# A change to a kernel

A Trainium2 kernel in raw Bass for eight cores. Each change is traced through the code before it is run; then its result is given, and at the end why.

## The inputs

From the reference program:

~~~python
kernel_name = 'mk_hybrid_d2_jaxref_1024_d737d4'
~~~

The reference program's inputs, by name, type and shape, before any split over the cores:

~~~text
L0_attn_a_x: float32 [8, 2048, 1024]
L0_attn_a_W_qkv: float32 [3072, 1024]
L0_attn_a_W_out: float32 [1024, 1024]
L0_attn_a_b_out: float32 [1024]
L0_attn_b_W_q: float32 [1024, 1024]
L0_attn_b_W_k: float32 [1024, 1024]
L0_attn_b_W_v: float32 [1024, 1024]
L0_attn_b_W_o: float32 [1024, 1024]
L0_attn_b_k_lod1: float32 [64, 2048]
L0_attn_b_v_lod1: float32 [64, 2048]
L0_attn_b_k_lod2: float32 [64, 2048]
L0_attn_b_v_lod2: float32 [64, 2048]
L0_ffn_w12: float32 [8, 2048, 1024]
L0_ffn_w3: float32 [8, 1024, 1024]
L0_ffn_shared_w1: float32 [4096, 1024]
L0_ffn_shared_w2: float32 [4096, 1024]
L0_ffn_shared_w3: float32 [1024, 4096]
L0_ffn_router_w: float32 [8, 1024]
L0_ffn_expert_bias: float32 [8]
L1_attn_a_W_DQ: float32 [1024, 32]
L1_attn_a_b_DQ: float32 [32]
L1_attn_a_W_UQ: float32 [32, 1024]
L1_attn_a_b_UQ: float32 [1024]
L1_attn_a_W_DKV: float32 [1024, 32]
L1_attn_a_b_DKV: float32 [32]
L1_attn_a_W_UK: float32 [32, 1024]
L1_attn_a_b_UK: float32 [1024]
L1_attn_a_W_UV: float32 [32, 1024]
L1_attn_a_b_UV: float32 [1024]
L1_attn_a_W_QR: float32 [32, 256]
L1_attn_a_b_QR: float32 [256]
L1_attn_a_W_KR: float32 [1024, 32]
L1_attn_a_b_KR: float32 [32]
L1_attn_a_W_O: float32 [1024, 1024]
L1_attn_a_b_O: float32 [1024]
L1_attn_b_Wq_w: float32 [1024, 1024]
L1_attn_b_Wq_b: float32 [1024]
L1_attn_b_Wk_w: float32 [1024, 1024]
L1_attn_b_Wk_b: float32 [1024]
L1_attn_b_Wv_w: float32 [1024, 1024]
L1_attn_b_Wv_b: float32 [1024]
L1_attn_b_Wo_w: float32 [1024, 1024]
L1_attn_b_Wo_b: float32 [1024]
L1_ffn_ln_gamma: float32 [1024]
L1_ffn_ln_beta: float32 [1024]
L1_ffn_mu: float32 [1024, 16, 16]
L1_ffn_scale: float32 [1]
L1_ffn_w1: float32 [16, 1024, 256]
L1_ffn_b1: float32 [16, 256]
L1_ffn_w2: float32 [16, 256, 1024]
L1_ffn_b2: float32 [16, 1024]
~~~

## The kernel

This version passes the check below. Parts that the changes do not touch are left out, as marked.

~~~python
import numpy as np
import ml_dtypes
from contextlib import ExitStack, contextmanager
import concourse.bass as bass
import concourse.mybir as mybir
from concourse.bass_utils import run_bass_kernel_spmd
F32 = mybir.dt.float32
BF16 = mybir.dt.bfloat16
AF = mybir.ActivationFunctionType
ALU = mybir.AluOpType
AX = mybir.AxisListType
BF = ml_dtypes.bfloat16
D = 1024
N = 2048
NT = N // 128
DC = D // 128
# ... lines 17 to 145 left out
class P:
# ... lines 147 to 155 left out
    def sem(self, name):
# ... lines 157 to 160 left out
    def put(self, eng, fn, inc, wait):
        w = []
        for it in wait:
            if it is None:
                continue
            self.sem(it[0])
            if self.passed[eng].get(it[0], 0) >= it[1]:
                continue
            self.passed[eng][it[0]] = it[1]
            w = [x for x in w if x[0] != it[0]] + [it]
        tok = None
        if inc:
            self.sem(inc)
            self.cnt[inc] += 16 if inc.startswith("D") else 1
            tok = (inc, self.cnt[inc])
        self.q[eng].append((fn, inc, w))
        return tok
    def mm(self, fn, wait=(), inc=True):
        return self.put("tensor", fn, "pe" if inc else None, wait)
    def ve(self, fn, wait=()):
        return self.put("vector", fn, "dve", wait)
    def sc(self, fn, wait=()):
        return self.put("scalar", fn, "act", wait)
    def po(self, fn, wait=()):
        return self.put("gpsimd", fn, "gp", wait)
    def _emit(self, eng, fn, inc, wait):
# ... lines 187 to 192 left out
        return self.put(eng, fn, inc, w + list(wait or []))
    def t(self, fn, wait=None):
        return self._emit("tensor", fn, "pe", wait)
    def v(self, fn, wait=None):
        return self._emit("vector", fn, "dve", wait)
    def s(self, fn, wait=None):
        return self._emit("scalar", fn, "act", wait)
    def g(self, fn, wait=None):
        return self._emit("gpsimd", fn, "gp", wait)
    def dma(self, fn, wait=None, q="sync", sem=None):
        return self._emit(q, fn, sem or ("Dsy" if q == "sync" else "Dgp"), wait)
# ... lines 204 to 207 left out
    def mmgroup(self, entries):
        last = None
        nn = len(entries)
        for i, (fn, w) in enumerate(entries):
            last = self.t(lambda e, fn=fn, i=i: fn(e, i == 0, i == nn - 1), wait=w)
        return last
    def group(self, fns, wait=()):
        nn = len(fns)
        tok = None
        for i, fn in enumerate(fns):
            tok = self.mm(lambda e, fn=fn, i=i: fn(e, i == 0, i == nn - 1),
                          wait if i == 0 else (), inc=(i == nn - 1))
        return tok
    def bar(self, engines=("tensor", "vector", "scalar", "gpsimd")):
        waits = [(s, cc) for s, cc in self.cnt.items() if cc > 0]
        for en in engines:
            self.put(en, None, None, waits)
# ... lines 225 to 228 left out
    def flush(self, blk):
        for en in ENGINES:
# ... lines 231 to 233 left out
            def runner(e, items=items):
                for fn, inc, waits in items:
                    ahead = waits if fn is None else waits[:-1]
# ... lines 237 to 258 left out
def _sbt(nc, name, shape, dt):
    _UNIQ[0] += 1
    return nc.sbuf_tensor(f"{name}_{_UNIQ[0]}", shape, dt)
# ... lines 262 to 264 left out
def make_ctx(nc, es, p, W, io_names):
    c = Ctx()
    c.nc, c.es, c.p, c.W = nc, es, p, W
    c.hbm = {}
    for name, arr in W.items():
        dt = BF16 if arr.dtype == BF else F32
        c.hbm[name] = nc.dram_tensor(name, list(arr.shape), dt, kind="ExternalInput").ap()
    for name, shape, kind in io_names:
        c.hbm[name] = nc.dram_tensor(name, shape, F32, kind=kind).ap()
    sb = lambda nm, sh, dt=F32: es.enter_context(_sbt(nc, "S_" + nm, sh, dt))
    c.sb = sb
    c.xT = [sb(f"xT{i}", [128, N]) for i in range(DC)]
    c.yT = [sb(f"yT{i}", [128, N], BF16) for i in range(DC)]
    c.ident = sb("ident", [128, 128], BF16)
    c.ones_col_bf = sb("ones_col_bf", [128, 1], BF16)
    c.ones_row_bf = sb("ones_row_bf", [1, 128], BF16)
    c.ones_bf = sb("ones_bf", [128, 128], BF16)
# ... lines 282 to 285 left out
    c.epscol = sb("epscol", [128, 1])
    return c
def load_consts(c):
# ... lines 289 to 293 left out
    for nm, dst in (("ident_bf", c.ident), ("ones_col_bf", c.ones_col_bf),
                    ("ones_row_bf", c.ones_row_bf)):
        tok = p.dma(lambda e, nm=nm, dst=dst: e.dma_start(out=dst[:], in_=c.hbm[nm]))
    p.dwait(tok)
    p.barall()
class Bank:
    def __init__(self, ap):
        self.ap = ap
        self.free = []
def ln_bufs(c, E, double=False):
    L = Ctx()
    L.xb = [E(_sbt(c.nc, f"nxb{i}", [128, 512], BF16)) for i in range(4)]
# ... lines 306 to 385 stand in the diff
    for h in range(2):
        tok = c.p.put("gpsimd", lambda e, h=h: e.dma_start(
            out=dst[:, 4 * h:4 * h + 4, :], in_=src[:, 4 * h:4 * h + 4, col0:col0 + cols]),
            sem, wait)
    return tok
def emit_attn(c, cfg):
    p, nc = c.p, c.nc
    causal = cfg["causal"]
    scale = cfg["scale"]
    with scope(c) as ses:
        E = ses.enter_context
# ... lines 397 to 408 left out
        bank = [Bank(ps[:, 512 * i:512 * (i + 1)]) for i in range(8)]
# ... lines 410 to 416 left out
        w_t = {}
        def load_qk(pr, wait=()):
# ... lines 419 to 423 left out
        for j, nm in enumerate(("bq_col", "bk_col", "bout_col")):
# ... lines 425 to 429 left out
        ytok = {}
# ... lines 431 to 433 left out
        proj_banks = [bank[i] for i in (0, 1, 2, 3)]
        def nxt(banks):
            rot[0] += 1
            return banks[rot[0] % len(banks)]
# ... lines 438 to 452 left out
        def qk_block(pr, j, nb, b, wait=()):
            sl = slice(512 * nb, 512 * (nb + 1))
            w = wqk[pr % 2][j]
            for i in range(DC):
                tok = p.mm(lambda e, i=i: e.matmul(
                    b.ap, w[:, i, :], c.yT[i][:, sl], start=(i == 0), stop=(i == DC - 1)),
                    b.free + [ytok[nb][-1], w_t[pr][j]] if i == 0 else (), inc=(i == DC - 1))
                if i < DC - 1:
                    yield
            dst = qa[pr] if j == 0 else kt_[pr % 2]
            s = scale if j == 0 else 1.0
            if cfg.get("bq_col"):
                ev = p.ve(lambda e: e.tensor_scalar(
                    dst[:, sl], b.ap, bcols[:, 8 * j + pr:8 * j + pr + 1], s,
                    ALU.add, ALU.mult), [tok] + b_t + list(wait))
            else:
                ev = p.ve(lambda e: e.tensor_scalar_mul(dst[:, sl], b.ap, s),
                          [tok] + list(wait))
            b.free = [ev]
            qk_t[(pr, j, nb)] = ev
            qk_t[(pr, "mm")] = tok
            yield
# ... lines 475 to 477 left out
        def norm_bound(pr, banks):
            mx = []
            for j in range(2):
                for nb in range(4):
                    sl = slice(512 * nb, 512 * (nb + 1))
                    src = qa[pr] if j == 0 else kt_[pr % 2]
                    sq = p.ve(lambda e, src=src, sl=sl: e.tensor_mul(
# ... lines 485 to 492 left out
            m1 = p.ve(lambda e: e.tensor_reduce(nb_t[:, 0:1], nb_mx[:, 0:4], AX.X, ALU.max), [m])
            m2 = p.ve(lambda e: e.tensor_reduce(nb_t[:, 1:2], nb_mx[:, 4:8], AX.X, ALU.max), [m])
            m3 = p.ve(lambda e: e.tensor_mul(nb_t[:, 2:3], nb_t[:, 0:1], nb_t[:, 1:2]), [m2])
            l1 = p.sc(lambda e: e.activation(nb_t[:, 3:4], nb_t[:, 2:3], AF.Ln), [m3])
            l2 = p.sc(lambda e: e.activation(nb_t[:, 4:5], nb_t[:, 3:4], AF.Exp, scale=0.5),
                      [l1])
            nb_tok[pr] = p.ve(lambda e: e.tensor_scalar(
                nbias[pr % 2][:], nb_t[:, 4:5], -1.0, -2.0, ALU.mult, ALU.add),
                [l2, exp_last.get(pr - 2)])
            yield
        with scope(c) as les:
            L = ln_bufs(c, les.enter_context)
            if cfg.get("bv_row"):
# ... lines 506 to 524 stand in the diff
                    for i in range(DC):
                        sl = slice(512 * nb, 512 * (nb + 1))
                        L.done.append(p.po(lambda e, i=i, sl=sl: e.tensor_add(
                            c.xT[i][:, sl], c.xT[i][:, sl], c.yT[i][:, sl]),
                            [ytok[nb][i]]))
# ... lines 530 to 532 left out
        pt = [E(_sbt(nc, f"apt{i}", [128, 2, 512], BF16)) for i in range(3)]
# ... lines 534 to 541 left out
        for _ in norm_bound(0, fb):
# ... lines 543 to 574 left out
        for pr in range(8):
# ... lines 576 to 662 left out
    c.ytok = dt("mytok", [N, 1024], BF16)
# ... lines 664 to 667 left out
def moe_cast(c, n, wait=()):
    for _ in range(n):
# ... lines 670 to 673 left out
        rows = slice(128 * e8, 128 * e8 + 128)
        c.mw_t = c.p.put("gpsimd", lambda e, u=u, rows=rows: e.dma_start(
            out=c.mw[u][rows, :], in_=c.hbm["moe_u"][u, rows, :]), "Dmc", wait)
def emit_moe(c):
# ... lines 678 to 680 left out
    with scope(c) as ses:
        E = ses.enter_context
# ... lines 683 to 695 left out
        bank = [Bank(ps[:, 512 * i:512 * (i + 1)]) for i in range(8)]
        rot = [0]
        def nxt(banks):
            rot[0] += 1
            return banks[rot[0] % len(banks)]
        s12_t, s3_t = {}, {}
        def load_s12(k, wait=()):
            if k < 32:
                s12_t[k] = p.put("gpsimd", lambda e: e.dma_start(
                    out=sw12[k % 3][:], in_=c.hbm["moe_sw12_p"][k]), f"Dms{k % 3}", wait)
        def load_s3(u, wait=()):
            if u < 8:
                s3_t[u] = p.put("gpsimd", lambda e: e.dma_start(
                    out=sw3[u % 2][:], in_=c.hbm["moe_sw3_p"][u]), f"Dmt{u % 2}", wait)
# ... lines 710 to 715 left out
        for nm, dst in (("m_ltri", tri), ("m_idf", idf), ("m_tokid", tokid)):
            cst = p.put("sync", lambda e, nm=nm, dst=dst: e.dma_start(
                out=dst[:], in_=c.hbm[nm]), "Dmq", ())
        with scope(c) as les:
# ... lines 720 to 725 left out
            sc, sl_, m8, gt, eq, pre, mk, pm, i0, i1, cum, tot = (
# ... lines 727 to 729 left out
            ne, nt8, st = f32("mne", [8]), f32("mnt", [8]), f32("mst", [8])
# ... lines 731 to 735 left out
            for nm, dst in (("m_iota", iot), ("m_thr", thr16), ("m_pcol", pcol)):
                cst = p.put("sync", lambda e, nm=nm, dst=dst: e.dma_start(
                    out=dst[:], in_=c.hbm[nm]), "Dmq", ())
            zt = p.po(lambda e: e.memset(zero[:], 0.0))
            z_t = p.put("sync", lambda e: e.dma_start(
                out=c.slots.rearrange("(p i) two -> p (i two)", p=128), in_=zero[:]),
                "Dmz", [zt])
# ... lines 743 to 758 stand in the diff
                    b = nxt(bank[0:3])
                    tv = b.ap.bitcast(BF16)
                    w = list(b.free)
                    for i in range(DC):
                        mm = p.mm(lambda e, i=i, nt=nt, tv=tv: e.transpose(
# ... lines 764 to 775 left out
            V = lambda fn, w=(): p.ve(fn, w)
# ... lines 777 to 1044 left out
        for _ in range(26):
# ... lines 1046 to 1056 left out
        for _ in sh:
            pass
        p.barall()
def emit_l0b(c):
    p, nc = c.p, c.nc
    SC = 1.0 / 8.0
    with scope(c) as ses:
        E = ses.enter_context
# ... lines 1065 to 1081 left out
        bank = [Bank(ps[:, 512 * i:512 * (i + 1)]) for i in range(8)]
# ... lines 1083 to 1088 left out
        w_t = {}
        wv_t = {}
        def load_qk(pr, wait=()):
            w_t[pr] = [p.put("gpsimd", lambda e, j=j, k=k: e.dma_start(
                out=wqk[pr % 2][j], in_=c.hbm[f"l0b_w{k}_p"][pr]), f"Dw{k}{pr % 2}", wait)
                for j, k in enumerate("qk")]
        def load_v(g, wait=()):
            wv_t[g] = p.put("gpsimd", lambda e: e.dma_start(
                out=wv[g % 2], in_=c.hbm["l0b_wv_p"][g]), f"Dwv{g % 2}", wait)
# ... lines 1098 to 1107 left out
        ytok = {}
        rot = [0]
        def nxt(banks):
            rot[0] += 1
            return banks[rot[0] % len(banks)]
# ... lines 1113 to 1120 left out
        def v_tile(g, nt, b):
# ... lines 1122 to 1128 left out
            ev = p.sc(lambda e: e.activation(vt[g % 2][:, nt, :], b.ap[:, 0:256], AF.Copy),
                      [tok, av_last.get(2 * g - 3)])
            b.free = [ev]
            v_t[g] = ev
            v_mm[g] = tok
# ... lines 1134 to 1147 stand in the diff
            p.put("gpsimd", lambda e: e.dma_start(out=cos2, in_=c.hbm["rope_cos2"]), "Dl0",
                  ln_done + [spill_t])
            rope_t = p.put("gpsimd", lambda e: e.dma_start(out=sin2, in_=c.hbm["rope_sin2"]),
                           "Dl0", ())
            kl_t = p.put("gpsimd", lambda e: e.dma_start(out=kl2, in_=c.hbm["l0b_klod1gT2"]),
                         "Dl1", ())
        pt = [E(_sbt(nc, f"bpt{i}", [128, 2, 512], BF16)) for i in range(3)]
# ... lines 1155 to 1159 left out
        t1 = E(_sbt(nc, "bt1", [128, 512], F32))
# ... lines 1161 to 1167 left out
        def qk_block(pr, j, nb):
            sl = slice(512 * nb, 512 * (nb + 1))
            w = wqk[pr % 2][j]
            b = nxt(fb)
            for i in range(DC):
                tok = p.mm(lambda e, i=i, b=b: e.matmul(
                    b.ap, w[:, i, :], c.yT[i][:, sl], start=(i == 0), stop=(i == DC - 1)),
                    b.free + [ytok[nb][-1], w_t[pr][j]] if i == 0 else (), inc=(i == DC - 1))
                if i < DC - 1:
                    yield 1
            qk_t[(pr, "mm")] = tok
            dst = qa[pr] if j == 0 else kt_[pr % 2]
            s = SC if j == 0 else 1.0
            e1 = p.ve(lambda e, b=b: e.scalar_tensor_tensor(
                hs[:], b.ap, s, sin2[:, sl], ALU.mult, ALU.mult),
                [tok, rope_t, hs_free[0]] + ln_done)
            e2 = p.ve(lambda e, b=b: e.scalar_tensor_tensor(
                t1[:], b.ap, s, cos2[:, sl], ALU.mult, ALU.mult), [t1_free[0]])
            b.free = [e2]
            yield
            b = nxt(fb)
            pm = p.mm(lambda e, b=b: e.matmul(b.ap, pisb[:], hs[:], start=True, stop=True),
                      b.free + [e1, c_t])
            hs_free[0] = pm
            e3 = p.ve(lambda e, b=b: e.tensor_tensor(dst[:, sl], t1[:], b.ap, ALU.add),
                      [pm, e2] + ([s_last.get(pr - 2)] if j == 1 else []))
            b.free = [e3]
            t1_free[0] = e3
            qk_t[(pr, j, nb)] = e3
            yield
# ... lines 1198 to 1357 left out
        for _ in next_pair(0):
# ... lines 1359 to 1376 left out
        for pr in range(8):
# ... lines 1378 to 1485 left out
def emit_l1a(c):
    p, nc = c.p, c.nc
    SC = float(1.0 / np.sqrt(160.0))
    with scope(c) as ses:
        E = ses.enter_context
# ... lines 1491 to 1506 left out
        pt = [E(_sbt(nc, f"lpt{i}", [128, 2, 512], BF16)) for i in range(4)]
# ... lines 1508 to 1517 left out
        bank = [Bank(ps[:, 512 * i:512 * (i + 1)]) for i in range(8)]
        def cast_in(dst, name, sem):
            return p.put("gpsimd", lambda e: e.dma_start(out=dst, in_=c.hbm[name]), sem, ())
# ... lines 1521 to 1533 left out
        def nxt(banks):
            rot[0] += 1
            return banks[rot[0] % len(banks)]
        fb = [bank[6], bank[7]]
        sq_free = [None]
        def norm_max(src, rows, out, banks, wait):
            sq = p.ve(lambda e: e.tensor_mul(sqk[0:rows, :], src, src), wait + [sq_free[0]])
# ... lines 1541 to 1551 left out
        with scope(c) as les:
            L = ln_bufs(c, les.enter_context)
            ytok = {}
            def latents(nb):
                sl = slice(512 * nb, 512 * (nb + 1))
                b = bank[nb % 2]
                tok = p.group([lambda e, st, sp, i=i: e.matmul(
                    b.ap[0:96, :], wc[:, i, :], c.yT[i][:, sl], start=st, stop=sp)
                    for i in range(DC)], b.free + [ytok[nb][-1], wc_t])
                k_t[nb] = p.ve(lambda e: e.tensor_scalar(
                    ka[0:64, sl], b.ap[0:64, :], bc[0:64, 0:1], None, ALU.add),
                    [tok, bc_t, one_t])
                q_t[nb] = p.ve(lambda e: e.tensor_scalar(
                    cq[0:32, sl], b.ap[64:96, :], bc[64:96, 0:1], None, ALU.add), [tok])
                b.free = [q_t[nb]]
                km_t.append(norm_max(ka[0:65, sl], 65, mxk[:, nb:nb + 1],
                                     [bank[2], bank[3]], [k_t[nb]]))
                for j in range(4):
                    kt = 4 * nb + j
                    tb = bank[2 + j % 2]
                    tv = tb.ap.bitcast(BF16)[:, 0:32]
                    tr = p.mm(lambda e, tv=tv, kt=kt: e.transpose(
                        tv, ka[0:32, 128 * kt:128 * (kt + 1)], c.ident[0:32, 0:32]),
                        tb.free + [k_t[nb]])
# ... lines 1576 to 1589 stand in the diff
        nb_t = {}
        qc_free = [None, None]
        s_done = {}
        e_done = {}
        def prep(u):
# ... lines 1595 to 1597 left out
            mt = None
# ... lines 1599 to 1687 left out
        for _ in prep(0):
# ... lines 1689 to 1756 left out
def emit_smoe(c):
    p, nc = c.p, c.nc
    RING = 4
    with scope(c) as ses:
        E = ses.enter_context
        w1r = [E(_sbt(nc, f"sw1{i}", [128, DC, 256], BF16)) for i in range(RING)]
        w2r = [E(_sbt(nc, f"sw2{i}", [128, 2, 1024], BF16)) for i in range(RING)]
        mub = E(_sbt(nc, "smu", [128, DC, 256], BF16))
        gcol = E(_sbt(nc, "sgc", [128, 8], F32))
        bcol = E(_sbt(nc, "sbc", [128, 8], F32))
        scol = E(_sbt(nc, "ssc", [128, 1], F32))
        b1 = E(_sbt(nc, "sb1", [128, 2, 16], F32))
        xnt = E(_sbt(nc, "sxn", [128, NT, 1024], BF16))
        eT = E(_sbt(nc, "seT", [128, 2, N], BF16))
        combT = E(_sbt(nc, "scb", [128, 2, N], BF16))
        rnt = E(_sbt(nc, "srnt", [128, NT], F32))
        mt = E(_sbt(nc, "smt", [128, NT], F32))
        zt = E(_sbt(nc, "szt", [128, NT], F32))
        cx = [E(_sbt(nc, f"scx{i}", [128, 256], F32)) for i in range(2)]
        cn = [E(_sbt(nc, f"scn{i}", [128, 256], BF16)) for i in range(2)]
        one1 = E(_sbt(nc, "sone", [1, 1], F32))
        tiny = E(_sbt(nc, "stiny", [128, 4], F32))
        ps = E(_pst(nc, "sps", [128, 8 * 512], F32))
        bank = [Bank(ps[:, 512 * i:512 * (i + 1)]) for i in range(8)]
# ... lines 1781 to 1796 stand in the diff
        sm_t = p.dma(lambda e: e.dma_start(
            out=scol[:], in_=c.hbm["sm_scale"].broadcast_to([128, 1])))
        one_t = p.ve(lambda e: e.memset(one1[:], 1.0))
        rot = [0]
# ... lines 1801 to 1807 stand in the diff
            rnrep = les.enter_context(_sbt(nc, "srn", [128, 512], F32))
            sqm = [les.enter_context(_sbt(nc, f"ssq{i}", [128, 512], BF16)) for i in range(2)]
            rmu = les.enter_context(_sbt(nc, "srmu", [128, 256], F32))
            sq_free = [None, None]
            ytok = {}
            b = nxt(work)
            for i in range(DC):
                sq = p.ve(lambda e, i=i: e.tensor_mul(sqm[i % 2][:, 0:256], mub[:, i, :],
# ... lines 1816 to 1819 left out
            m1 = p.ve(lambda e, b=b: e.tensor_scalar_max(rmu[:], b.ap[:, 0:256], 1e-24), [mm])
            b.free = [m1]
            l1 = p.sc(lambda e: e.activation(rmu[:], rmu[:], AF.Ln), [m1])
# ... lines 1823 to 1828 left out
            cb_t = {}
            rn_free = [None]
            cx_free = [None, None]
            cn_free = [None, None]
            xn_t = {}
# ... lines 1834 to 1854 stand in the diff
                    w = tb.free + [yt[-1]]
                    for i in range(DC):
                        mm = p.mm(lambda e, i=i, nt=nt, tv=tv: e.transpose(
                            tv[:, 128 * i:128 * (i + 1)],
                            c.yT[i][:, 128 * nt:128 * (nt + 1)], c.ident[:]),
                            w, inc=(i == DC - 1))
                        w = ()
# ... lines 1862 to 1867 stand in the diff
                        b.ap, mub[:, i, 128 * a:128 * (a + 1)], c.yT[i][:, sl],
                        start=st, stop=sp) for i in range(DC)], b.free + [yt[-1], mu_ok])
# ... lines 1870 to 1875 stand in the diff
                    mm = p.mm(lambda e, j=j, b=b: e.matmul(
                        b.ap[:, j:j + 1], rnrep[0:1, 128 * j:128 * (j + 1)], one1[:],
                        start=True, stop=True), w, inc=(j == 3))
                    w = ()
                rt = p.ve(lambda e, b=b: e.tensor_copy(rnt[:, 4 * nb:4 * nb + 4], b.ap[:, 0:4]),
# ... lines 1881 to 1927 stand in the diff
        hb = [E(_sbt(nc, f"shb{i}", [128, 2, 4, 16], F32)) for i in range(2)]
        so = E(_sbt(nc, "sso", [128, 2, 1024], BF16))
        b2 = E(_sbt(nc, "sb2", [128, 1024], F32))
        hz_t = p.po(lambda e: e.memset(hT[:], 0.0), ln_done)
# ... lines 1932 to 1935 left out
        for a in range(2):
            m1 = p.ve(lambda e, a=a: e.tensor_reduce(tiny[:, a:a + 1], eT[:, a, :], AX.X, ALU.max),
# ... lines 1938 to 1940 left out
            ex = p.sc(lambda e, a=a: e.activation(eT[:, a, :], eT[:, a, :], AF.Exp,
                                                  bias=tiny[:, a:a + 1],
                                                  accum_out=tiny[:, 2 + a:3 + a]), [m2])
            rz = p.ve(lambda e, a=a: e.reciprocal(tiny[:, 2 + a:3 + a], tiny[:, 2 + a:3 + a]), [ex])
            nm = p.ve(lambda e, a=a: e.tensor_scalar_mul(eT[:, a, :], eT[:, a, :],
                                                         tiny[:, 2 + a:3 + a]), [rz])
        dt_t = None
        for q in range(4):
            tb = nxt(tsp)
            tv = tb.ap.bitcast(BF16).rearrange("p (n x) -> p n x", n=4)
# ... lines 1951 to 1961 left out
        si_t = None
        for dc in range(DC):
            b = nxt(work)
# ... lines 1965 to 1987 stand in the diff
                        w = []
            h2 = hb[q % 2]
            ad = p.ve(lambda e, q=q, hv=hv, h2=h2: e.tensor_tensor(
                h2[:], hv, b1[:, :, 4 * q:4 * q + 4].unsqueeze(3).broadcast_to([128, 2, 4, 16]),
                ALU.add), [mm, hb_free[q % 2], sm_t])
# ... lines 1993 to 2000 left out
            for n2 in range(2):
                b = sobank[a][n2]
                w = (b.free if q % 2 == 0 else []) + [gl]
                for k in range(4):
                    par, f = k // 2, k % 2
# ... lines 2006 to 2019 stand in the diff
                        w = []
                if q % 2 == 1:
                    so_t[a] = p.ve(lambda e, a=a, n2=n2, b=b: e.tensor_tensor(
                        so[:, a, 512 * n2:512 * (n2 + 1)], b.ap,
                        b2[:, 512 * n2:512 * (n2 + 1)], ALU.add), [mm, b2_t])
# ... lines 2025 to 2034 stand in the diff
            for dc in range(DC):
                b = nxt(ob)
                mm = p.group([lambda e, st, sp, a=a, dc=dc, sl=sl, b=b: e.matmul(
                    b.ap, so[:, a, 128 * dc:128 * (dc + 1)], combT[:, a, sl],
                    start=st, stop=sp) for a in range(2)], b.free + [so_t[0], so_t[1], cb_t[3]])
# ... lines 2040 to 2066 left out
def build_program(W, steps):
    nc = bass.Bass("TRN2", target_bir_lowering=False)
    with ExitStack() as es:
# ... lines 2070 to 2084 left out
        for i in range(DC):
            tok = p.dma(lambda e, i=i: e.dma_start(
                out=c.hbm["xout"][128 * i:128 * (i + 1), :], in_=c.xT[i][:]),
                wait=[("dve", p.cnt.get("dve", 0)), ("act", p.cnt.get("act", 0))])
# ... lines 2089 to 2092 left out
    _ = (inputs["L0_attn_b_v_lod1"], inputs["L0_attn_b_k_lod2"],
         inputs["L0_attn_b_v_lod2"])
# ... lines 2095 to 2106 left out
~~~

## The check

Each version is built for the chip and then run in the instruction-level simulator with its race detector on. The run must end, and the outputs must be finite and agree with the reference within bounds. A version can fail by a data race, a semaphore race, a deadlock, NaN or inf, wrong values, a read of memory that it has not written, or a refusal by the build. The simulator fills memory that was never written with NaN and refuses most reads of bytes that still belong to an earlier tile. The race detector takes semaphore waits and drains, with what follows from them, as order. Queue order serves between TensorE's matmuls and transposes, except in the row-tile case below; on another engine it does not order a compute instruction's write after an earlier compute instruction's read, whatever the distance. It also counts as data races, when nothing orders them, two engines on one PSUM bank and 32-partition quadrant, reads included; two matmuls from different row tiles of one tiling mode into one bank and quadrant; and two Pool instructions in which different Q7 cores both read or both write the same 16 partitions, the cores being counted from each operand's start partition. A wait on an engine's compute instruction covers its earlier compute instructions. Most reads of SBUF or PSUM bytes last written under another tensor's name are refused, padding included.

## Change 1, to the kernel above

~~~diff
--- before.py
+++ after.py
@@ -306,80 +306,96 @@
     L.sq = [E(_sbt(c.nc, f"nsq{i}", [128, 512], BF16)) for i in range(4)]
     L.nx = 2 if double else 3
     L.xm = [E(_sbt(c.nc, f"nxm{i}", [128, 512], F32)) for i in range(L.nx)]
-    L.mean = E(_sbt(c.nc, "nmean", [128, 512], F32))
+    L.mean = [E(_sbt(c.nc, f"nmean{i}", [128, 512], F32)) for i in range(2)]
     L.msq = E(_sbt(c.nc, "nmsq", [128, 512], F32))
     L.rs = E(_sbt(c.nc, "nrs", [128, 512], F32))
-    L.var = L.msq if double else L.rs
     L.double = double
-    L.xbfree = [None] * 4
-    L.sqfree = [None] * 4
-    L.xmfree = [None] * 3
-    L.meanfree = None
-    L.msqfree = None
-    L.rsfree = None
-    L.k = 0
-    L.kx = 0
     L.done = []
     return L
-def ln_stats(c, L, nb, bsum, bsq, xtok):
+def ln_blocks(c, L, banks, ytok, gcol=None, bcol=None, gtok=()):
     p = c.p
-    sl = slice(512 * nb, 512 * (nb + 1))
-    for i in range(DC):
-        r = L.k % 4
-        L.k += 1
-        cb = p.ve(lambda e, r=r, i=i: e.tensor_copy(L.xb[r][:], c.xT[i][:, sl]),
-                  [xtok, L.xbfree[r]])
-        sq = p.sc(lambda e, r=r, i=i: e.activation(L.sq[r][:], c.xT[i][:, sl], AF.Square),
-                  [xtok, L.sqfree[r]])
-        L.xbfree[r] = p.mm(lambda e, r=r, i=i: e.matmul(
-            bsum.ap, c.ones_bf[:], L.xb[r][:], start=(i == 0), stop=(i == DC - 1)),
-            [cb] + (bsum.free if i == 0 else []))
-        L.sqfree[r] = p.mm(lambda e, r=r, i=i: e.matmul(
-            bsq.ap, c.ones_bf[:], L.sq[r][:], start=(i == 0), stop=(i == DC - 1)),
-            [sq] + (bsq.free if i == 0 else []))
-        last = (L.xbfree[r], L.sqfree[r])
-    mean = p.ve(lambda e: e.tensor_scalar_mul(L.mean[:], bsum.ap, 1.0 / 1024.0),
-                [last[0], L.meanfree])
-    msq = p.sc(lambda e: e.activation(L.msq[:], L.mean[:], AF.Square), [mean, L.msqfree])
-    var = p.ve(lambda e: e.scalar_tensor_tensor(L.var[:], bsq.ap, 1.0 / 1024.0, L.msq[:],
-                                                ALU.mult, ALU.subtract),
-               [last[1], msq, L.rsfree])
-    bsum.free = [mean]
-    bsq.free = [var]
-    ln = p.sc(lambda e: e.activation(L.rs[:], L.var[:], AF.Ln, bias=c.epscol[:, 0:1]),
-              [var, L.rsfree])
-    rs = p.sc(lambda e: e.activation(L.rs[:], L.rs[:], AF.Exp, scale=-0.5), [ln])
-    if L.double:
-        a = p.ve(lambda e: e.tensor_mul(L.var[:], L.var[:], L.rs[:]), [rs])
-        a = p.ve(lambda e: e.tensor_mul(L.var[:], L.var[:], L.rs[:]), [a])
-        ln = p.sc(lambda e: e.activation(L.var[:], L.var[:], AF.Ln, bias=c.epscol[:, 0:1]), [a])
-        r2 = p.sc(lambda e: e.activation(L.var[:], L.var[:], AF.Exp, scale=-0.5), [ln])
-        rs = p.ve(lambda e: e.tensor_mul(L.rs[:], L.rs[:], L.var[:]), [r2])
-    L.msqfree = rs if L.double else var
-    return mean, rs
-def ln_norm(c, L, nb, stats, ytok, gcol=None, bcol=None, gtok=()):
-    p = c.p
-    mean, rs = stats
-    sl = slice(512 * nb, 512 * (nb + 1))
-    for i in range(DC):
-        r = L.kx % L.nx
-        L.kx += 1
-        sb = p.po(lambda e, r=r, i=i: e.tensor_sub(L.xm[r][:], c.xT[i][:, sl], L.mean[:]),
-                  [mean, L.xmfree[r]])
-        if gcol is None:
-            y = ym = p.ve(lambda e, r=r, i=i: e.tensor_mul(
-                c.yT[i][:, sl], L.xm[r][:], L.rs[:]), [sb, rs])
+    xbf, sqf, xmf = [None] * 4, [None] * 4, [None] * 3
+    mean_t, rs_t, mean_f = {}, {}, [None, None]
+    last_f = [None]
+    def sums(nb):
+        sl = slice(512 * nb, 512 * (nb + 1))
+        bsum, bsq = banks[nb % 2]
+        for i in range(DC):
+            r = i % 4
+            cb = p.ve(lambda e, r=r, i=i: e.tensor_copy(L.xb[r][:], c.xT[i][:, sl]), [xbf[r]])
+            sq = p.sc(lambda e, r=r, i=i: e.activation(L.sq[r][:], c.xT[i][:, sl], AF.Square),
+                      [sqf[r]])
+            xbf[r] = p.mm(lambda e, r=r, i=i: e.matmul(
+                bsum.ap, c.ones_bf[:], L.xb[r][:], start=(i == 0), stop=(i == DC - 1)),
+                [cb] + (bsum.free if i == 0 else []))
+            sqf[r] = p.mm(lambda e, r=r, i=i: e.matmul(
+                bsq.ap, c.ones_bf[:], L.sq[r][:], start=(i == 0), stop=(i == DC - 1)),
+                [sq] + (bsq.free if i == 0 else []))
+            m_sum, m_sq = xbf[r], sqf[r]
+            yield
+        m = L.mean[nb % 2]
+        mean = p.ve(lambda e: e.tensor_scalar_mul(m[:], bsum.ap, 1.0 / 1024.0),
+                    [m_sum, mean_f[nb % 2]])
+        mean_t[nb] = mean
+        yield
+        msq = p.sc(lambda e: e.activation(L.msq[:], m[:], AF.Square), [mean, last_f[0]])
+        v = L.msq if L.double else L.rs
+        var = p.ve(lambda e: e.scalar_tensor_tensor(v[:], bsq.ap, 1.0 / 1024.0, L.msq[:],
+                                                    ALU.mult, ALU.subtract),
+                   [m_sq, msq, last_f[0]])
+        bsq.free = [var]
+        yield
+        ln = p.sc(lambda e: e.activation(L.rs[:], v[:], AF.Ln, bias=c.epscol[:, 0:1]),
+                  [var, last_f[0]])
+        if not L.double:
+            rs = p.sc(lambda e: e.activation(bsum.ap, L.rs[:], AF.Exp, scale=-0.5), [ln, mean])
+            last_f[0] = rs
         else:
-            ym = p.ve(lambda e, r=r, i=i: e.tensor_mul(L.xm[r][:], L.xm[r][:], L.rs[:]),
-                      [sb, rs])
-            y = p.sc(lambda e, r=r, i=i: e.activation(
-                c.yT[i][:, sl], L.xm[r][:], AF.Identity, bias=bcol[:, i:i + 1],
-                scale=gcol[:, i:i + 1]), [ym] + list(gtok))
-        L.xmfree[r] = y
-        ytok.append(y)
-    L.meanfree = sb
-    L.rsfree = ym
-    L.done = [sb, y, rs, ym]
+            a = p.sc(lambda e: e.activation(L.rs[:], L.rs[:], AF.Exp, scale=-0.5), [ln])
+            yield
+            a = p.ve(lambda e: e.tensor_mul(L.msq[:], L.msq[:], L.rs[:]), [a])
+            a = p.ve(lambda e: e.tensor_mul(L.msq[:], L.msq[:], L.rs[:]), [a])
+            ln = p.sc(lambda e: e.activation(L.msq[:], L.msq[:], AF.Ln, bias=c.epscol[:, 0:1]),
+                      [a])
+            r2 = p.sc(lambda e: e.activation(L.msq[:], L.msq[:], AF.Exp, scale=-0.5), [ln])
+            yield
+            rs = p.ve(lambda e: e.tensor_mul(bsum.ap, L.rs[:], L.msq[:]), [r2, mean])
+            last_f[0] = rs
+        rs_t[nb] = rs
+        yield
+    kx = 0
+    for _ in sums(0):
+        yield None
+    for nb in range(4):
+        ahead = sums(nb + 1) if nb < 3 else iter(())
+        ytok[nb] = []
+        sl = slice(512 * nb, 512 * (nb + 1))
+        bsum, m = banks[nb % 2][0], L.mean[nb % 2]
+        for i in range(DC):
+            r = kx % L.nx
+            kx += 1
+            sb = p.po(lambda e, r=r, i=i, sl=sl, m=m: e.tensor_sub(
+                L.xm[r][:], c.xT[i][:, sl], m[:]), [mean_t[nb], xmf[r]])
+            if gcol is None:
+                y = ym = p.ve(lambda e, r=r, i=i, sl=sl, bsum=bsum: e.tensor_mul(
+                    c.yT[i][:, sl], L.xm[r][:], bsum.ap), [sb, rs_t[nb]])
+            else:
+                ym = p.ve(lambda e, r=r, bsum=bsum: e.tensor_mul(
+                    L.xm[r][:], L.xm[r][:], bsum.ap), [sb, rs_t[nb]])
+                y = p.sc(lambda e, r=r, i=i, sl=sl: e.activation(
+                    c.yT[i][:, sl], L.xm[r][:], AF.Identity, bias=bcol[:, i:i + 1],
+                    scale=gcol[:, i:i + 1]), [ym] + list(gtok))
+            xmf[r] = y
+            ytok[nb].append(y)
+            next(ahead, None)
+            next(ahead, None)
+            yield None
+        for _ in ahead:
+            pass
+        bsum.free = [ym]
+        mean_f[nb % 2] = sb
+        L.done = [sb, y, rs_t[nb], ym]
+        yield nb
 def load_wide(c, name, dst, col0, cols, sem, wait=()):
     src = c.hbm[name].rearrange("(i p) c -> p i c", p=128)
     tok = None
@@ -506,19 +522,13 @@
                 bv[0] = les.enter_context(_sbt(nc, "abv", [128, 1024], F32))
                 bv[1] = p.dma(lambda e: e.dma_start(
                     out=bv[0][:], in_=c.hbm[cfg["bv_row"]].broadcast_to([128, 1024])))
-            st = {}
-            for nb in range(5):
-                if nb < 4:
-                    st[nb] = ln_stats(c, L, nb, bank[4 + 2 * (nb % 2)], bank[5 + 2 * (nb % 2)],
-                                      None)
-                    ytok[nb] = []
-                    ln_norm(c, L, nb, st[nb], ytok[nb])
-                if nb > 0:
-                    for nt in range(4 * nb - 4, 4 * nb):
+            for nb in ln_blocks(c, L, [(bank[4], bank[5]), (bank[6], bank[7])], ytok):
+                if nb is not None:
+                    for nt in range(4 * nb, 4 * nb + 4):
                         for h in range(2):
                             tok = v_tile(nt, nxt(proj_banks), h)
                     for j in range(2):
-                        for _ in qk_block(0, j, nb - 1, nxt(proj_banks)):
+                        for _ in qk_block(0, j, nb, nxt(proj_banks)):
                             pass
             if cfg["add_y"]:
                 for nb in range(4):
@@ -743,16 +753,11 @@
             ytok = {}
             yst_t = [None, None]
             rb = bank[3]
-            for nb in range(5):
-                if nb < 4:
-                    s = ln_stats(c, L, nb, bank[4 + 2 * (nb % 2)], bank[5 + 2 * (nb % 2)],
-                                 None)
-                    ytok[nb] = []
-                    ln_norm(c, L, nb, s, ytok[nb])
-                if nb == 0:
+            for nb in ln_blocks(c, L, [(bank[4], bank[5]), (bank[6], bank[7])], ytok):
+                if nb is None:
                     continue
-                for nt in range(4 * nb - 4, 4 * nb):
-                    yt = ytok[nb - 1]
+                for nt in range(4 * nb, 4 * nb + 4):
+                    yt = ytok[nb]
                     r_mm = p.group([lambda e, s0, s1, i=i, nt=nt: e.matmul(
                         rb.ap[:, 8 * nt:8 * nt + 8], c.yT[i][:, 128 * nt:128 * (nt + 1)],
                         rsl[:, i, :], start=s0, stop=s1) for i in range(DC)], [yt[-1], r_t])
@@ -1134,14 +1139,9 @@
             yield
         with scope(c) as les:
             L = ln_bufs(c, les.enter_context)
-            for nb in range(5):
-                if nb < 4:
-                    st = ln_stats(c, L, nb, bank[4 + 2 * (nb % 2)], bank[5 + 2 * (nb % 2)],
-                                  None)
-                    ytok[nb] = []
-                    ln_norm(c, L, nb, st, ytok[nb])
-                if nb > 0:
-                    for nt in range(4 * nb - 4, 4 * nb):
+            for nb in ln_blocks(c, L, [(bank[4], bank[5]), (bank[6], bank[7])], ytok):
+                if nb is not None:
+                    for nt in range(4 * nb, 4 * nb + 4):
                         for _ in v_tile(0, nt, nxt(bank[0:4])):
                             pass
             ln_done = list(L.done)
@@ -1576,14 +1576,9 @@
                     v_t.append(p.ve(lambda e, tv=tv, kt=kt: e.tensor_copy(vl[:, kt, :], tv),
                                     [tr]))
                     tb.free = [v_t[-1]]
-            for nb in range(5):
-                if nb < 4:
-                    st = ln_stats(c, L, nb, bank[4 + 2 * (nb % 2)], bank[5 + 2 * (nb % 2)],
-                                  None)
-                    ytok[nb] = []
-                    ln_norm(c, L, nb, st, ytok[nb])
-                if nb > 0:
-                    latents(nb - 1)
+            for nb in ln_blocks(c, L, [(bank[4], bank[5]), (bank[6], bank[7])], ytok):
+                if nb is not None:
+                    latents(nb)
         km = p.ve(lambda e: e.tensor_reduce(mxk[:, 4:5], mxk[:, 0:4], AX.X, ALU.max),
                   km_t[-1:])
         qa_t = {}
@@ -1781,16 +1776,27 @@
         mu_t = p.put("gpsimd", lambda e: e.dma_start(out=mub[:], in_=c.hbm["sm_mu_p"]),
                      "Ds0", ())
         w_t = {}
-        w_free = {}
-        def load_expert(ex):
+        xflat = xnt[:].rearrange("p n x -> p (n x)")
+        w1x, w2x = {}, {}
+        for ex in range(16):
             r = ex % RING
-            w_t[ex] = [
-                p.put("gpsimd", lambda e: e.dma_start(out=w1r[r][:], in_=c.hbm["sm_w1_p"][ex]),
-                      f"Dsw1{r}", w_free.get(ex - RING, ())),
-                p.put("gpsimd", lambda e: e.dma_start(out=w2r[r][:], in_=c.hbm["sm_w2_p"][ex]),
-                      f"Dsw2{r}", ())]
-        for ex in range(RING):
-            load_expert(ex)
+            if ex // RING in (0, 3):
+                a1, a2 = w1r[r][:], w2r[r][:]
+            elif ex // RING == 1:
+                a1 = c.yT[2 * r][:].rearrange("p (i x) -> p i x", i=DC)
+                a2 = c.yT[2 * r + 1][:].rearrange("p (f x) -> p f x", f=2)
+            else:
+                a1 = xflat[:, 4096 * r:4096 * r + 2048].rearrange("p (i x) -> p i x", i=DC)
+                a2 = xflat[:, 4096 * r + 2048:4096 * (r + 1)].rearrange("p (f x) -> p f x", f=2)
+            w1x[ex], w2x[ex] = a1, a2
+        def load_four(q, wait=()):
+            for ex in range(4 * q, 4 * q + 4):
+                w_t[ex] = [
+                    p.put("gpsimd", lambda e, ex=ex: e.dma_start(
+                        out=w1x[ex], in_=c.hbm["sm_w1_p"][ex]), f"Dsw1{ex % RING}", wait),
+                    p.put("gpsimd", lambda e, ex=ex: e.dma_start(
+                        out=w2x[ex], in_=c.hbm["sm_w2_p"][ex]), f"Dsw2{ex % RING}", wait)]
+        load_four(0)
         for nm, dst in (("sm_gamma_col", gcol[:]), ("sm_beta_col", bcol[:]),
                         ("sm_b1_p", b1[:])):
             p.dma(lambda e, nm=nm, dst=dst: e.dma_start(out=dst, in_=c.hbm[nm]))
@@ -1801,7 +1807,7 @@
         def nxt(banks):
             rot[0] += 1
             return banks[rot[0] % len(banks)]
-        work = bank[3:6]
+        work = bank[4:6]
         tsp = bank[6:8]
         with scope(c) as les:
             L = ln_bufs(c, les.enter_context, double=True)
@@ -1834,21 +1840,18 @@
             def route(nb):
                 sl = slice(512 * nb, 512 * (nb + 1))
                 yt = ytok[nb]
-                b = bank[2]
-                w = list(b.free)
-                for i in range(DC):
-                    sq = p.ve(lambda e, i=i: e.tensor_mul(
-                        sqm[i % 2][:], c.yT[i][:, sl], c.yT[i][:, sl]), [yt[i], sq_free[i % 2]])
-                    sq_free[i % 2] = mm = p.mm(lambda e, i=i, b=b: e.matmul(
-                        b.ap, c.ones_bf[:], sqm[i % 2][:], start=(i == 0),
-                        stop=(i == DC - 1)), w + [sq])
-                    w = []
-                m1 = p.ve(lambda e, b=b: e.tensor_scalar_max(rnrep[:], b.ap, 1e-24),
-                          [mm, rn_free[0]])
-                b.free = [m1]
-                l1 = p.sc(lambda e: e.activation(rnrep[:], rnrep[:], AF.Ln), [m1])
-                rn = p.sc(lambda e: e.activation(rnrep[:], rnrep[:], AF.Exp, scale=-0.5), [l1])
+                lb = bank[2]
+                w0 = list(lb.free)
                 for j in range(4):
+                    for i in (2 * j, 2 * j + 1):
+                        sq = p.sc(lambda e, i=i: e.activation(
+                            sqm[i % 2][:], c.yT[i][:, sl], AF.Square), [yt[i], sq_free[i % 2]])
+                        sq_free[i % 2] = mm = p.mm(lambda e, i=i: e.matmul(
+                            lb.ap, c.ones_bf[:], sqm[i % 2][:], start=(i == 0),
+                            stop=(i == DC - 1)), w0 + [sq])
+                        w0 = []
+                    l_mm = mm
+                    yield
                     nt = 4 * nb + j
                     tb = nxt(tsp)
                     tv = tb.ap.bitcast(BF16)
@@ -1862,6 +1865,13 @@
                     xn_t[nt] = p.ve(lambda e, nt=nt, tv=tv: e.tensor_copy(xnt[:, nt, :], tv),
                                     [mm])
                     tb.free = [xn_t[nt]]
+                    yield
+                m1 = p.ve(lambda e: e.tensor_scalar_max(rnrep[:], lb.ap, 1e-24),
+                          [l_mm, rn_free[0]])
+                lb.free = [m1]
+                l1 = p.sc(lambda e: e.activation(rnrep[:], rnrep[:], AF.Ln), [m1])
+                rn = p.sc(lambda e: e.activation(rnrep[:], rnrep[:], AF.Exp, scale=-0.5), [l1])
+                yield
                 for a in range(2):
                     b = nxt(work)
                     mm = p.group([lambda e, st, sp, i=i, a=a, b=b: e.matmul(
@@ -1870,6 +1880,7 @@
                     log_t[(a, nb)] = p.ve(lambda e, a=a, b=b: e.tensor_tensor(
                         eT[:, a, sl], b.ap, rnrep[:], ALU.mult), [mm, rn])
                     b.free = [log_t[(a, nb)]]
+                    yield
                 b = nxt(work)
                 w = b.free + [rn, one_t]
                 for j in range(4):
@@ -1881,47 +1892,64 @@
                           [mm])
                 b.free = [rt]
                 rn_free[0] = mm
+                yield
                 tb = nxt(tsp)
                 tv = tb.ap.bitcast(BF16).rearrange("p (a x) -> p a x", a=2)
                 w2 = list(tb.free)
-                for j in range(4):
-                    nt = 4 * nb + j
-                    b = nxt(work)
-                    mm = p.group([lambda e, st, sp, i=i, nt=nt, b=b: e.matmul(
-                        b.ap[:, 0:256], c.yT[i][:, 128 * nt:128 * (nt + 1)], mub[:, i, :],
-                        start=st, stop=sp) for i in range(DC)], b.free)
-                    mx = p.ve(lambda e, nt=nt, b=b: e.tensor_reduce(
-                        mt[:, nt:nt + 1], b.ap[:, 0:256], AX.X, ALU.max), [mm])
-                    mn = p.ve(lambda e, nt=nt: e.scalar_tensor_tensor(
-                        mt[:, nt:nt + 1], mt[:, nt:nt + 1], -1.0, rnt[:, nt:nt + 1],
-                        ALU.mult, ALU.mult), [mx, rt])
-                    r = nt % 2
-                    ex = p.sc(lambda e, nt=nt, b=b, r=r: e.activation(
-                        cx[r][:], b.ap[:, 0:256], AF.Exp, bias=mt[:, nt:nt + 1],
-                        scale=rnt[:, nt:nt + 1], accum_out=zt[:, nt:nt + 1]),
-                        [mn, cx_free[r]])
-                    b.free = [ex]
-                    rz = p.ve(lambda e, nt=nt: e.reciprocal(zt[:, nt:nt + 1], zt[:, nt:nt + 1]),
-                              [ex])
-                    nm = p.ve(lambda e, nt=nt, r=r: e.tensor_scalar_mul(
-                        cn[r][:], cx[r][:], zt[:, nt:nt + 1]), [rz, cn_free[r]])
-                    cx_free[r] = nm
-                    for a in range(2):
-                        mm = p.mm(lambda e, a=a, j=j, r=r, tv=tv: e.transpose(
-                            tv[:, a, 128 * j:128 * (j + 1)], cn[r][:, 128 * a:128 * (a + 1)],
-                            c.ident[:]), w2 + [nm], inc=(a == 1))
-                        w2 = []
-                    cn_free[r] = mm
-                cb_t[nb] = p.ve(lambda e, tv=tv: e.tensor_copy(combT[:, :, sl], tv), [mm])
+                before = None
+                for j in range(5):
+                    if j < 4:
+                        nt = 4 * nb + j
+                        b = nxt(work)
+                        mm = p.group([lambda e, st, sp, i=i, nt=nt, b=b: e.matmul(
+                            b.ap[:, 0:256], c.yT[i][:, 128 * nt:128 * (nt + 1)], mub[:, i, :],
+                            start=st, stop=sp) for i in range(DC)], b.free)
+                        y_read[0] = mm
+                        mx = p.ve(lambda e, nt=nt, b=b: e.tensor_reduce(
+                            mt[:, nt:nt + 1], b.ap[:, 0:256], AX.X, ALU.max), [mm])
+                        mn = p.ve(lambda e, nt=nt: e.scalar_tensor_tensor(
+                            mt[:, nt:nt + 1], mt[:, nt:nt + 1], -1.0, rnt[:, nt:nt + 1],
+                            ALU.mult, ALU.mult), [mx, rt])
+                        r = nt % 2
+                        ex = p.sc(lambda e, nt=nt, b=b, r=r: e.activation(
+                            cx[r][:], b.ap[:, 0:256], AF.Exp, bias=mt[:, nt:nt + 1],
+                            scale=rnt[:, nt:nt + 1], accum_out=zt[:, nt:nt + 1]),
+                            [mn, cx_free[r]])
+                        b.free = [ex]
+                    if j > 0:
+                        pt, pr, pex = before
+                        rz = p.ve(lambda e, pt=pt: e.reciprocal(
+                            zt[:, pt:pt + 1], zt[:, pt:pt + 1]), [pex])
+                        nm = p.ve(lambda e, pt=pt, pr=pr: e.tensor_scalar_mul(
+                            cn[pr][:], cx[pr][:], zt[:, pt:pt + 1]), [rz, cn_free[pr]])
+                        cx_free[pr] = nm
+                        for a in range(2):
+                            mm = p.mm(lambda e, a=a, j=j - 1, pr=pr: e.transpose(
+                                tv[:, a, 128 * j:128 * (j + 1)],
+                                cn[pr][:, 128 * a:128 * (a + 1)], c.ident[:]),
+                                w2 + [nm], inc=(a == 1))
+                            w2 = []
+                        cn_free[pr] = mm
+                    if j < 4:
+                        before = (nt, r, ex)
+                    yield
+                cb_t[nb] = p.ve(lambda e: e.tensor_copy(combT[:, :, sl], tv), [mm])
                 tb.free = [cb_t[nb]]
-            for nb in range(5):
-                if nb < 4:
-                    st = ln_stats(c, L, nb, bank[0], bank[1], None)
-                    ytok[nb] = []
-                    ln_norm(c, L, nb, st, ytok[nb], gcol, bcol, [sm_t])
-                if nb > 0:
-                    route(nb - 1)
+            y_read = [None]
+            routing = iter(())
+            for nb in ln_blocks(c, L, [(bank[0], bank[1]), (bank[3], bank[1])], ytok, gcol,
+                                bcol, [sm_t]):
+                if nb is None:
+                    for _ in range(3):
+                        next(routing, None)
+                else:
+                    for _ in routing:
+                        pass
+                    routing = route(nb)
+            for _ in routing:
+                pass
             ln_done = L.done + [cb_t[3]]
+            load_four(1, [y_read[0]])
         dtok = E(_sbt(nc, "sdt", [128, NT, 256], BF16))
         siT = E(_sbt(nc, "ssi", [128, DC, 256], BF16))
         hT = E(_sbt(nc, "shT", [128, 2, 8, 4, 16], BF16))
@@ -1965,23 +1993,24 @@
             mm = p.group([lambda e, st, sp, dc=dc, nt=nt, b=b: e.matmul(
                 b.ap[:, 0:256], xnt[:, nt, 128 * dc:128 * (dc + 1)], dtok[:, nt, :],
                 start=st, stop=sp) for nt in range(NT)], b.free + [dt_t, xn_t[15]])
+            si_mm = mm
             si_t = p.ve(lambda e, dc=dc, b=b: e.tensor_copy(siT[:, dc, :], b.ap[:, 0:256]), [mm])
             b.free = [si_t]
         hbank = bank[6:8]
         sobank = [[bank[0], bank[1]], [bank[2], bank[3]]]
         hb_free = [None, None]
         so_t = [None, None]
+        load_four(2, [si_mm])
         for q in range(4):
             b = hbank[q % 2]
             hv = b.ap[:, 0:128].rearrange("p (f x s) -> p f x s", f=2, x=4)
             w = b.free + [si_t]
             for j in range(4):
                 ex = 4 * q + j
-                r = ex % RING
                 for f in range(2):
                     for i in range(DC):
-                        mm = p.mm(lambda e, i=i, j=j, f=f, r=r, ex=ex, hv=hv: e.matmul(
-                            hv[:, f, j, :], w1r[r][:, i, 128 * f:128 * (f + 1)],
+                        mm = p.mm(lambda e, i=i, j=j, f=f, ex=ex, hv=hv: e.matmul(
+                            hv[:, f, j, :], w1x[ex][:, i, 128 * f:128 * (f + 1)],
                             siT[:, i, 16 * ex:16 * (ex + 1)],
                             start=(i == 0), stop=(i == DC - 1)),
                             w + [w_t[ex][0]], inc=(i == DC - 1))
@@ -2006,14 +2035,13 @@
                     for x in range(2):
                         pr = 2 * q + x
                         ex = 2 * pr + par
-                        r = ex % RING
                         rows = 32 * (pr % 4)
-                        mm = p.mm(lambda e, b=b, rows=rows, f=f, pr=pr, par=par, r=r, n2=n2, k=k:
+                        mm = p.mm(lambda e, b=b, rows=rows, f=f, pr=pr, par=par, ex=ex, n2=n2, k=k:
                                   e.matmul(
                                       b.ap[rows:rows + 32, :],
                                       hT[:, f, pr, 2 * par:2 * par + 2, :].rearrange(
                                           "p y s -> p (y s)"),
-                                      w2r[r][:, f, 512 * n2:512 * (n2 + 1)],
+                                      w2x[ex][:, f, 512 * n2:512 * (n2 + 1)],
                                       start=(k == 0), stop=(k == 3),
                                       tile_position=(0, rows)),
                                   w + [w_t[ex][1]], inc=(k == 3 and x == 1))
@@ -2025,10 +2053,8 @@
                     b.free = [so_t[a]]
             if q == 1:
                 b2_t = load_b2(1, [so_t[0]])
-            for j in range(4):
-                w_free[4 * q + j] = [mm]
-            for ex in range(4 * q + RING, min(16, 4 * q + RING + 4)):
-                load_expert(ex)
+            if q == 0:
+                load_four(3, [mm])
         ob = bank[4:8]
         for nb in range(4):
             sl = slice(512 * nb, 512 * (nb + 1))
~~~

### Trace

1. Hunks in order.
- `ln_bufs`: `L.mean` becomes two [128,512] F32 buffers. `L.var` and the free lists go.
- `ln_stats`/`ln_norm` become the generator `ln_blocks`. The sums of block nb+1 are issued between the normalisations of block nb, and 1/std is written into the PSUM bank `bsum`.
- `emit_attn`, `emit_moe`, `emit_l0b`, `emit_l1a`: their loops use `ln_blocks` with banks 4/5 and 6/7.
- `emit_smoe` loads: `load_expert` becomes `load_four`. Experts 4-7 land in `c.yT`, 8-11 in `xnt`, 0-3 and 12-15 in the rings. Semaphores stay `Dsw1{r}`, `Dsw2{r}`.
- `work` becomes banks 4 and 5. LN uses banks 0, 1, 3.
- `route` becomes a generator, and its squares move from VectorE to ScalarE.
- `load_four(1,[y_read[0]])`, `load_four(2,[si_mm])` and `load_four(3,[mm])` are added. `w_free` goes. The matmuls read `w1x`/`w2x`.

2. `ln_blocks`, non-double. nb=0: sums(0) uses pair 0 and runs whole. During norm(0), two `next(ahead)` per i give 16 steps against 11 yields, so sums(1) on pair 1 is fully issued. sums(2) returns to pair 0 during norm(1), after `bsum.free = [ym]` of norm(0). Its first matmul takes `bsum.free`, so VectorE's reads of 1/std in that bank are over. At nb=3, `ahead` is empty. Every wait names an instruction issued earlier in the program, so no cycle of waits forms.

3. Could mean be overwritten too early? `L.mean[0]` is rewritten in sums(2) and waits `mean_f[0]`, the last Pool `tensor_sub` of block 0. ScalarE's `msq` also read it: `m_sum` of sums(2) waits `ym` of block 0, which waits `rs_t[0]`, which follows `msq`. Ordered.

4. `L.msq` and `L.rs`: `msq`, `var` and `ln` all wait `last_f[0]`, the last reader of the previous block. The double branch chains a, a, ln, r2, rs, each waiting on its predecessor. The write `activation(bsum.ap, ...)` waits `mean`, which read the bank. The Trainium skill's PSUM page lets ScalarE and VectorE write 4-byte dtypes, and these are F32. `tensor_mul(yT, xm, bsum.ap)` has a single PSUM input, so it is legal.

5. `xm`: Pool waits `xmf[r]`, which is y; with gcol that is the ScalarE write after the in-place VectorE product. `xb` and `sq` wait the matmul that read them. These close on their own tokens.

6. `add_y` in `emit_attn`: Pool writes `xT` after `ytok[nb][i]`, which waits `rs_t[nb]`, hence every `cb` and `sq` of that block. `L.done` still holds the list being appended to.

7. `route`: lb is bank 2, work is 4/5, tsp is 6/7, LN is 0/1/3, so no bank is shared. Both lists have length 2 and share `rot`; each bank's `free` is taken at use. Routes do not overlap: `for _ in routing` drains one before the next starts, and 3×8 = 24 steps exceed 17 yields.

8. `rnrep` is rewritten by `m1` of the next route after VectorE's two `log_t` reads. The old squares on VectorE carried that order to PE; now they are on ScalarE. Is a VectorE order still there? Transposes of `cn` on PE wait `nm`, a VectorE instruction after both `log_t`. The next `l_mm` follows them on PE, and `m1` waits `l_mm`. Ordered.

9. SBUF in `emit_smoe`, bytes per partition. The growth is 2048 for the second mean, and the sum must be formed.
- Context: `xT` 8×8192 = 65536, `yT` 8×4096 = 32768, `ident` 256, `ones_col_bf` 2, `ones_row_bf` 256, `ones_bf` 256, `epscol` 4. Together 99078.
- Step: `w1r` 16384, `w2r` 16384, `mub` 4096, `gcol` 32, `bcol` 32, `scol` 4, `b1` 128, `xnt` 32768, `eT` 8192, `combT` 8192, `rnt`/`mt`/`zt` 192, `cx` 2048, `cn` 1024, `one1` 4, `tiny` 16. Together 89496, running 188574.
- LN, double: `xb` 4096, `sq` 4096, `xm` 2×2048 = 4096, `mean` 2×2048 = 4096, `msq` 2048, `rs` 2048. Together 20480.
- `rnrep` 2048, `sqm` 2048, `rmu` 1024: 5120.
- Total 214174.

10. The SBUF page of the Trainium skill gives 224 KiB less a 16 KiB descriptor scratch, about 208 KiB = 212992. The new total is 1182 bytes over; the old one was 212126, under by 866. The later phase (`dtok` 8192, `siT` 4096, `hT` 2048, `hb` 1024, `so` 4096, `b2` 4096) also gives 188574 + 23552 = 212126, so the passing version already fills the budget. Hidden lines 282-285 and padding can only add. Nothing in the diff shrinks: the rings keep 4 slots and `xnt`, `yT` were already there. `L.nx = 2 if double` saves 2048, which the second mean spends again. The second mean does not fit.

11. Semaphores of the weight loads. `load_four(0)` makes `w_t[0][0]` = (`Dsw10`, 16). `load_four(1)` waits only `y_read[0]`, a PE matmul on `yT` and `mub`; `load_four(2)` waits only `si_mm`. Neither printed chain waits for `Dsw10` at 16, while the removed `w_free` did, through the matmuls that had waited on the weights. So at q=0 PE waits `Dsw10` ≥ 16 while loads of 32 and 48 may be adding to it. The DMA page of the Trainium skill warns that two DMAs in flight on one semaphore let a wait pass early. A barrier at the exit of `scope` is unseen, but `ln_done` passed to `hz_t` argues against one. A real semaphore race, later than the build.

12. Data side of those loads. `yT`: all PE reads precede `y_read[0]`, and PE waited ScalarE's squares. `xnt`: the last printed read is `si_mm`. Views are 4096·r+4096 ≤ 16384, in bounds and under the same names. Ring slots for 12-15 wait the last q=0 matmul. In order.

13. Ranking. The SBUF overflow in `emit_smoe` is met first and on every schedule, when the build allocates `nmean1` and the buffers after it. The semaphore race on `Dsw1{r}`/`Dsw2{r}` would come next if space were found. Forecast: the build should refuse the kernel for lack of SBUF.

Verdict before the run: the build refuses it (chance of passing: 6 in 100).

### Result

The version was refused by the build.

~~~text
AssertionError: ran out of SBUF while allocating tensor ssq1_376 (dt.bfloat16[128, 512]); need 1024B, have 288B (base=229056, top=229344)
  line 2123, in kernel: nc = build_program(W, list(ALL_STEPS))
  line 2109, in build_program: emit_step(c, stp)
  line 2088, in emit_step: emit_smoe(c)
  line 1815, in emit_smoe: sqm = [les.enter_context(_sbt(nc, f"ssq{i}", [128, 512], BF16)) for i in range(2)]
~~~

## Trying a fix

Steps 9 and 10 found the overflow: `ssq1` needs 1024 bytes, 288 remain, and `rmu` needs 1024 more, so 1760 are missing. Three-slot `xb` and `sq` rings return 2048. Step 11's race on `Dsw1{r}`/`Dsw2{r}` is mended by waits on the preceding loads.

~~~diff
--- before.py
+++ after.py
@@ -303,6 +303,6 @@
 def ln_bufs(c, E, double=False):
     L = Ctx()
-    L.xb = [E(_sbt(c.nc, f"nxb{i}", [128, 512], BF16)) for i in range(4)]
-    L.sq = [E(_sbt(c.nc, f"nsq{i}", [128, 512], BF16)) for i in range(4)]
+    L.xb = [E(_sbt(c.nc, f"nxb{i}", [128, 512], BF16)) for i in range(3)]
+    L.sq = [E(_sbt(c.nc, f"nsq{i}", [128, 512], BF16)) for i in range(3)]
     L.nx = 2 if double else 3
     L.xm = [E(_sbt(c.nc, f"nxm{i}", [128, 512], F32)) for i in range(L.nx)]
@@ -315,5 +315,5 @@
 def ln_blocks(c, L, banks, ytok, gcol=None, bcol=None, gtok=()):
     p = c.p
-    xbf, sqf, xmf = [None] * 4, [None] * 4, [None] * 3
+    xbf, sqf, xmf = [None] * 3, [None] * 3, [None] * 3
     mean_t, rs_t, mean_f = {}, {}, [None, None]
     last_f = [None]
@@ -322,5 +322,5 @@
         bsum, bsq = banks[nb % 2]
         for i in range(DC):
-            r = i % 4
+            r = i % 3
             cb = p.ve(lambda e, r=r, i=i: e.tensor_copy(L.xb[r][:], c.xT[i][:, sl]), [xbf[r]])
             sq = p.sc(lambda e, r=r, i=i: e.activation(L.sq[r][:], c.xT[i][:, sl], AF.Square),
@@ -1792,9 +1792,10 @@
         def load_four(q, wait=()):
             for ex in range(4 * q, 4 * q + 4):
+                w = list(wait) + w_t.get(ex - 4, [])
                 w_t[ex] = [
                     p.put("gpsimd", lambda e, ex=ex: e.dma_start(
-                        out=w1x[ex], in_=c.hbm["sm_w1_p"][ex]), f"Dsw1{ex % RING}", wait),
+                        out=w1x[ex], in_=c.hbm["sm_w1_p"][ex]), f"Dsw1{ex % RING}", w),
                     p.put("gpsimd", lambda e, ex=ex: e.dma_start(
-                        out=w2x[ex], in_=c.hbm["sm_w2_p"][ex]), f"Dsw2{ex % RING}", wait)]
+                        out=w2x[ex], in_=c.hbm["sm_w2_p"][ex]), f"Dsw2{ex % RING}", w)]
         load_four(0)
         for nm, dst in (("sm_gamma_col", gcol[:]), ("sm_beta_col", bcol[:]),
~~~

The rings shrink by 2048 bytes, exactly what the second mean added, so each `ln_bufs` returns to its old size and 288 bytes should remain after `rmu`. Reuse after three tiles still waits for the matmul token of that slot. Each later weight load waits for the earlier load on its semaphore, all issued before it, so no cycle arises. Left-out users of the LN banks remain the risk, since the build failure hid the simulation. Chance of passing: 77 in 100.

The patched version passed the check.

The run confirms that the space suffices and that the whole patched version satisfies the check; it was not run on a chip. The patch cures the overflow and keeps both mean buffers. It gives up one slot of `L.xb` and `L.sq` in every caller, though the message shows a shortage in `emit_smoe` alone; a size chosen by `double` would mend it there. The waits between weight loads were not tested alone. The reuse distance is three tiles only within a block: with `r = i % 3` and eight tiles, slots 0 and 1 are reused after two tiles where one block follows another, and the token of the slot covers that case too.

## Why change 1 failed

The build places SBUF tensors one after another under a fixed top, and a tensor that does not fit stops it, whatever the order of execution; the refusal prints the need, the room left, the base and the top. Before the change, a single mean buffer kept `emit_smoe` inside the space, with the four-slot rings of `ln_bufs` at full length.

On a chip. The build refuses this version, so no program exists and nothing reaches a chip.

The trace in hindsight. The verdict was right, and steps 9 and 10 decided it: 214174 B recounts correctly.

Step 10's "1182 bytes over" and "under by 866" rest on printed tensors only; the build's figures put the change 1760 over and the earlier kernel 288 under. The difference of 578 is 546 B of space not printed plus a ceiling 32 B lower, if the base counts the 16384 B scratch, which is likely but not stated.

Step 13's "when the build allocates `nmean1` and the buffers after it" holds only for the second half: `nmean1` itself fit.

Step 11's semaphore race was never run, since the build stopped first. In the patched version each load waits for the earlier loads of its slot, so its increment follows the one that PE's wait counts. No run shows whether a barrier at the exit of `scope`, whose lines are left out, had already removed the race.

To carry over. When a change doubles a shared buffer in a helper, add up SBUF in bytes for every caller, the fullest above all, including tensors allocated after the helper, and treat left-out lines as further cost.
